# A change to a kernel

A Trainium2 kernel in raw Bass. Each change is traced through the code before it is run; then its result is given, and at the end why.

## The inputs

From the reference program:

~~~python
kernel_name = 'mk_cond_seq_d4_seqx_r4_3467d0'
~~~

The reference program's inputs, by name, type and shape:

~~~text
x: float32 [16, 256, 256]
cond_256: float32 [16, 64]
L0_cond_attn_gamma_w: float32 [256, 64]
L0_cond_attn_beta_w: float32 [256, 64]
L0_cond_W_q: float32 [256, 256]
L0_cond_W_k: float32 [256, 256]
L0_cond_W_v: float32 [256, 256]
L0_cond_W_o: float32 [256, 256]
L0_cond_attn_alpha_w: float32 [256, 64]
L0_cond_ffn_gamma_w: float32 [256, 64]
L0_cond_ffn_beta_w: float32 [256, 64]
L0_cond_gate_w: float32 [1024, 256]
L0_cond_hidden_w: float32 [1024, 256]
L0_cond_out_w: float32 [256, 1024]
L0_cond_out_b: float32 [256]
L0_cond_ffn_alpha_w: float32 [256, 64]
L1_cond_norm_w: float32 [256, 64]
L1_cond_up_w: float32 [2048, 256]
L1_cond_down_w: float32 [256, 1024]
L2_cond_Wd: float32 [128, 256]
L2_cond_bd: float32 [128]
L2_cond_Wu: float32 [256, 128]
L2_cond_bu: float32 [256]
L2_cond_Wdd: float32 [32768, 64]
L2_cond_bdd: float32 [32768]
L2_cond_Wdu: float32 [32768, 64]
L2_cond_bdu: float32 [32768]
L3_cond_weight: float32 [256]
L3_cond_bias: float32 [256]
L3_cond_lin_w: float32 [256, 64]
L3_cond_lin_b: float32 [256]
~~~

## The kernel

This version passes the check below. Parts that the changes do not touch are left out, as marked.

~~~python
from contextlib import ExitStack
import concourse.bass as bass
from concourse import mybir
F32 = mybir.dt.float32
F32R = mybir.dt.float32r
BF16 = mybir.dt.bfloat16
ALU = mybir.AluOpType
ACT = mybir.ActivationFunctionType
AX_X = mybir.AxisListType.X
P = 128
NB, T, D = 16, 256, 256
C = 64
DC = D // P
TT = T // P
H, DH = 16, 16
NPAIR = H // 2
F = 1024
FC = F // P
UC = 4
UW = F // UC
BN = 128
SLOTS = 7
NHY, HYW = 16, 2048
MAGIC = 12582912.0
EPS_RMS, EPS_LN = 1e-6, 1e-5
A_GAMMA, A_BETA, NEG_ALPHA, F_GAMMA, F_BETA, F_ALPHA, ALPHA_B, L1_SCALE, OFFSET = range(9)
NPAR = 9
class Batch:
    def __init__(self, i, off=0):
        self.i, self.off = i, off
    def of(self, mul, add=0):
        return self.i * mul + (self.off * mul + add)
    def follows(self):
        return not isinstance(self.i, int) or self.i + self.off > 0
class Count:
    def __init__(self, sem, per=1):
        self.sem, self.per = sem, per
    def at(self, batch, k=None, back=0):
        return batch.of(self.per, (self.per if k is None else k) - back * self.per)
def known(eng, value):
    if not isinstance(value, int):
        eng.compute_val(value)
    return value
def build(nc, xT, condT, w_cond, w_qkvT, w_oT, w_ghT, w_outT, out_b, w_upT, w_downT,
          w_hyper, head_rows, adapt_w, adapt_b, bd, bu, ln_w, ln_b, lin_b, ident_in, out):
    with ExitStack() as ctx:
        def sb(name, shape, dt=F32, stack=ctx):
            return stack.enter_context(nc.sbuf_tensor(name, shape, dt))
        def sem(name, per=1):
            return Count(ctx.enter_context(nc.semaphore(name)), per)
        bank = [ctx.enter_context(nc.psum_tensor(f"bank{i}", [P, 512], F32)) for i in range(8)]
        def halves(i):
            return bank[i][:].rearrange("p (a n) -> p a n", a=2)
        q_dram = nc.dram_tensor("q_dram", [H * DH, 2, T], F32, kind="Internal").ap()
        k_dram = nc.dram_tensor("k_dram", [H * DH, 2, T], F32, kind="Internal").ap()
        cond_dram = nc.dram_tensor("cond_dram", [NB, P, NPAR * DC], F32, kind="Internal").ap()
        delta_dram = nc.dram_tensor("delta_dram", [NHY * HYW // 512, 2 * NB, 512], F32, kind="Internal").ap()
# ... lines 58 to 132 left out
        NRAW = len(raw)
# ... lines 134 to 143 left out
        gelu_g = sb("gelu_g", [P, 2, UW])
        act_u = sb("act_u", [P, TT, F])
        q_max = sb("q_max", [P, TT])
        q_clip = sb("q_clip", [P, TT])
        q_scale = sb("q_scale", [P, TT])
        q_back = sb("q_back", [P, TT])
        q_int = sb("q_int", [P, F], BF16)
        q_T = sb("q_T", [P, TT, FC, P], BF16)
        mlp_y = sb("mlp_y", [P, TT, D])
        x3 = sb("x3", [P, DC, T])
        adapt = sb("adapt", [P, 512])
        adapt_h = sb("adapt_h", [P, T])
        xc = sb("xc", [P, DC, T])
        sq4 = adapt[:].rearrange("p (c t) -> p c t", c=DC)
        y4 = sb("y4", [P, T])
        x_in_dma, x_res_dma = sem("x_in_dma", 32), sem("x_res_dma", 32)
        qk_dram_w, stack_dma = sem("qk_dram_w", 32), sem("stack_dma", 16 * 14)
        max_dma = sem("max_dma", 32)
        par_f_dma, adapt_dma, out_dma = sem("par_f_dma", 16), sem("adapt_dma", 64), sem("out_dma", 16)
        n1_act, n1_pe, n1_dve = sem("n1_act", 3), sem("n1_pe"), sem("n1_dve", 6)
        n2_act, n2_pe, n2_dve, n2_hi = sem("n2_act", 3), sem("n2_pe"), sem("n2_dve", 7), sem("n2_hi")
        n3_act, n3_pe, n3_dve, n3_hi = sem("n3_act", 3), sem("n3_pe"), sem("n3_dve", 7), sem("n3_hi")
        n4_act, n4_pe, n4_dve = sem("n4_act", 2), sem("n4_pe", 2), sem("n4_dve", 5)
        q_mm, k_mm, v_mm = sem("q_mm"), sem("k_mm"), sem("v_mm", TT)
        qk_hi, qk_lo, v_ready = sem("qk_hi", 2), sem("qk_lo", 2), sem("v_ready", 2)
        max_mm, max_red = sem("max_mm", 16), sem("max_red", 16)
        max_t, max_row = sem("max_t"), sem("max_row")
        s_mm, s_exp, pv_mm = sem("s_mm", 16), sem("s_exp", 16), sem("pv_mm", 4)
        den_act, o_dve = sem("den_act", 4), sem("o_dve", 16)
        wo_mm, x1_dve = sem("wo_mm"), sem("x1_dve", 2)
        g_mm, g_silu, g_dve, g_hi, g_lo = (sem(n, FC) for n in ("g_mm", "g_silu", "g_dve", "g_hi", "g_lo"))
        fo_mm, x2_dve = sem("fo_mm", FC), sem("x2_dve", 4)
        u_mm, u_gelu, u_dve = sem("u_mm", 8), sem("u_gelu", 8), sem("u_dve", 8)
        q_dve, qT_mm, qT_dve = sem("q_dve", 14), sem("qT_mm", 2), sem("qT_dve", 2)
        d_mm, y_dve, yT_mm, x3_dve, x2_cp = sem("d_mm", TT), sem("y_dve", 2), sem("yT_mm"), sem("x3_dve"), sem("x2_cp")
        adapt_w_ready, ad_mm, ad_h, au_mm, x4_dve = (sem("adapt_w_ready"), sem("ad_mm"), sem("ad_h"), sem("au_mm"),
                                                     sem("x4_dve", 2))
        y4_ln, x5_pool = sem("y4_ln"), sem("x5_pool", 4)
        cond_in, vec_in, small_in, qkv_in, wo_in = sem("cond_in"), sem("vec_in"), sem("small_in"), sem("qkv_in"), sem("wo_in")
        raw_in = [sem(f"raw_in{i}") for i in range(NRAW)]
        down_in, cond_mm, cond_out, init_dma = sem("down_in"), sem("cond_mm"), sem("cond_out"), sem("init_dma")
        blank, consts, init_dve, init_pool = sem("blank"), sem("consts"), sem("init_dve"), sem("init_pool")
        par_ready = sem("par_ready")
        tanh_act, table, ternary, abs_mm = sem("tanh_act"), sem("table"), sem("ternary"), sem("abs_mm")
        w_hi, w_lo = sem("w_hi"), sem("w_lo")
        hyper_in = [sem(f"hyper_in{i}") for i in range(4)]
        hyper_mm, hyper_ev, hyper_ev_dve = sem("hyper_mm"), sem("hyper_ev"), sem("hyper_ev_dve")
        hyper_out = [sem(f"hyper_out{i}") for i in range(4)]
        TABLE = 9 + 3 * DC
        HYPER_DVE = range(7, 11)
        TERNARY = 4 + 3 * 4
        def rows(t):
            return t.rearrange("(c p) t -> p c t", p=P)
        def bat(b):
            return b.of(1)
        def batch_of(tensor, b):
            return tensor[bass.ds(bat(b), 1)].rearrange("o a b -> (o a) b")
        def hyper_store(eng, n):
            eng.dma_start(delta_dram[4 * n:4 * n + 4].rearrange("g r n -> (g r) n"), hyper_s[:, n % 4, :])\
                .then_inc(hyper_out[n % 4].sem, 16)
        def whole(eng, run):
            run(Batch(0), None, None, Batch(1))
            run(Batch(1), Batch(0), None, Batch(2))
            run(Batch(2), Batch(1), Batch(0), Batch(3))
            with eng.Fori(3, NB - 1) as i:
                run(Batch(i), Batch(i, -1), Batch(i, -2), Batch(i, 1))
            run(Batch(NB - 1), Batch(NB - 2), Batch(NB - 3), None)
            run(None, Batch(NB - 1), Batch(NB - 2), None)
            run(None, None, Batch(NB - 1), None)
        def starts(b):
            return b is not None and not b.follows()
        with nc.Block() as block:
            @block.sync
            def _(sp):
                def load_x(b):
                    if b.follows():
                        sp.wait_ge(n1_dve.sem, n1_dve.at(b, back=1))
                    sp.dma_start(x_in[:], rows(batch_of(xT, b))).then_inc(x_in_dma.sem, 16)
                    sp.dma_start(par_a1[:].rearrange("p k c -> p (k c)"),
                                 batch_of(cond_dram, b)[:, A_GAMMA * DC:(A_BETA + 1) * DC]).then_inc(x_in_dma.sem, 16)
                def stack_qk(b):
                    for x, dram in enumerate((q_dram, k_dram)):
                        hi_value = known(sp, qk_hi.at(b, x + 1))
                        lo_value = known(sp, qk_lo.at(b, x + 1))
                        if b.follows():
                            left_value = known(sp, stack_dma.at(b, back=1))
                            sp.wait_ge(stack_dma.sem, left_value)
                        sp.wait_ge(qk_hi.sem, hi_value)
                        sp.wait_ge(qk_lo.sem, lo_value)
                        sp.dma_start(dram.rearrange("(t p) l n -> p t (l n)", p=P),
                                     qk_split[:, x].rearrange("p t l n -> p t (l n)").bitcast(F32)).then_inc(qk_dram_w.sem, 16)
                    if b.follows():
                        sp.wait_ge(s_mm.sem, s_mm.at(b, back=1))
                    for a in range(2):
                        sp.dma_start(q_stack[64 * a + 48:64 * a + 49, :, :].bitcast(F32), zero_row).then_inc(stack_dma.sem, 16)
                    sp.wait_ge(qk_dram_w.sem, qk_dram_w.at(b))
                    for dram, dst, parts in ((q_dram, q_stack, (0, 1, 0)), (k_dram, k_stack, (0, 0, 1))):
                        for a in range(2):
                            for c, part in enumerate(parts):
# ... lines 243 to 256 left out
                def run(a, f, g, nxt):
                    if nxt:
                        load_x(nxt)
                    if a:
                        load_res(a)
                    if f:
                        if f.follows():
                            sp.wait_ge(n3_dve.sem, n3_dve.at(f, back=1))
                        sp.dma_start(par_f[:].rearrange("p k c -> p (k c)"),
                                     batch_of(cond_dram, f)[:, F_ALPHA * DC:(L1_SCALE + 1) * DC]).then_inc(par_f_dma.sem, 16)
                    if g:
                        if starts(g):
                            for s in range(4):
                                sp.wait_ge(hyper_out[s].sem, 16 * NHY // 4)
                            sp.wait_ge(hyper_mm.sem, NHY)
                        else:
                            adapt_value = known(sp, au_mm.at(g, back=1))
                            par_value = known(sp, x5_pool.at(g, back=1))
                            sp.wait_ge(au_mm.sem, adapt_value)
                            sp.wait_ge(x5_pool.sem, par_value)
                        for c in range(DC):
                            sp.dma_start(adapt[:, c * BN:(c + 1) * BN],
                                         delta_dram[:, bass.ds(bat(g), 1), :][c * P // 4:(c + 1) * P // 4]
                                         .rearrange("m o (q n) -> m (o q) n", n=BN)).then_inc(adapt_dma.sem, 16)
                        sp.dma_start(adapt[:, 256:512],
                                     delta_dram[:, bass.ds(g.of(1, NB), 1), :][0:P // 2]
                                     .rearrange("m o (q n) -> m (o q) n", n=D)).then_inc(adapt_dma.sem, 16)
                        sp.dma_start(par_g[:], batch_of(cond_dram, g)[:, OFFSET * DC:(OFFSET + 1) * DC])\
                            .then_inc(adapt_dma.sem, 16)
                    if a:
                        row_value = known(sp, max_row.at(a))
                        mm_value = known(sp, max_mm.at(a))
                        sp.wait_ge(max_row.sem, row_value)
                        sp.wait_ge(max_mm.sem, mm_value)
                        for par in range(2):
                            sp.dma_start(q_stack[64 * par + 48:64 * par + 49, :, :].bitcast(F32),
                                         max_rows[NPAIR * par:NPAIR * (par + 1), :].bitcast(F32)).then_inc(max_dma.sem, 16)
                    if starts(a):
                        for n in HYPER_DVE:
                            sp.wait_ge(hyper_ev_dve.sem, n - HYPER_DVE[0] + 1)
                            hyper_store(sp, n)
                    if nxt:
                        stack_qk(nxt)
                    if g:
                        sp.wait_ge(x5_pool.sem, x5_pool.at(g))
                        sp.dma_start(rows(batch_of(out, g)), xc[:]).then_inc(out_dma.sem, 16)
# ... lines 303 to 307 left out
                sp.dma_start(cond_w, w_cond).then_inc(cond_in.sem, 16)
                sp.dma_start(w_qkv[:], w_qkvT.rearrange("(c p) n -> p c n", p=P)).then_inc(qkv_in.sem, 16)
                for dst, src in ((ln_w_c[:], ln_w), (lin_b_c, lin_b), (ln_b_c, ln_b), (out_b_c, out_b)):
                    sp.dma_start(dst, src).then_inc(vec_in.sem, 16)
# ... lines 312 to 318 left out
                for dst, src in ((ident, ident_in), (rows_of, head_rows), (bd_c, bd), (bu_c, bu), (adapt_base, adapt_w), (adapt_bias, adapt_b)):
                    sp.dma_start(dst[:], src).then_inc(small_in.sem, 16)
                sp.dma_start(w_o[:], w_oT.rearrange("(c p) n -> p c n", p=P)).then_inc(wo_in.sem, 16)
                sp.wait_ge(init_dma.sem, 32)
                stack_qk(Batch(0))
                sp.wait_ge(table.sem, TABLE - 1)
                sp.dma_start(cond_dram.rearrange("b p k -> p b k"),
                             par_t[:].rearrange("p b k c -> p b (k c)")).then_inc(cond_out.sem, 16)
                sp.wait_ge(cond_out.sem, 16)
                whole(sp, run)
                sp.wait_ge(out_dma.sem, 16 * NB)
            @block.gpsimd
            def _(pool):
                def layer_out(b):
                    pool.wait_ge(adapt_dma.sem, adapt_dma.at(b))
                    pool.wait_ge(n4_dve.sem, n4_dve.at(b))
                    pool.tensor_tensor(xc[:], xc[:], y4[:].rearrange("p (o t) -> p o t", o=1).broadcast_to([P, DC, T]), ALU.mult)\
                        .then_inc(x5_pool.sem, 1)
                    pool.wait_ge(x5_pool.sem, x5_pool.at(b, 1))
                    pool.tensor_tensor(pool_idle, pool_idle, pool_idle, ALU.mult).then_inc(x5_pool.sem, 1)
                    for c in range(DC):
                        pool.tensor_scalar(xc[:, c, :], xc[:, c, :], neg_w2[:, c:c + 1], par_g[:, c:c + 1], ALU.mult, ALU.add)\
                            .then_inc(x5_pool.sem, 1)
                def run(a, f, g, nxt):
                    if f:
                        for c in range(FC):
                            pool.wait_ge(g_hi.sem, g_hi.at(f, c + 1))
                            if f.follows() or c > 2:
                                pool.wait_ge(fo_mm.sem, fo_mm.at(f, c - 2))
                            pool.tensor_tensor(act_lo[:, c % 3, :], act_f[:, c % 2, :], act_hi[:, c % 3, :].bitcast(F32),
                                               ALU.subtract).then_inc(g_lo.sem, 1)
                    if g:
                        if starts(g):
                            pool.wait_ge(table.sem, TABLE)
                            pool.wait_ge(consts.sem, 6)
                            pool.wait_ge(init_pool.sem, 1)
                        pool.wait_ge(adapt_dma.sem, adapt_dma.at(g))
                        pool.tensor_tensor(adapt[:], adapt[:], adapt_base[:], ALU.add).then_inc(adapt_w_ready.sem, 1)
                        layer_out(g)
                def hyper_load(n):
                    if n >= 4:
                        pool.wait_ge(hyper_mm.sem, n - 3)
                    pool.dma_start(hyper[:, n % 4, :], w_hyper[:, n * HYW:(n + 1) * HYW]).then_inc(hyper_in[n % 4].sem, 16)
                def low_part(n):
                    _, hi, lo = raw[n]
                    pool.wait_ge(w_hi.sem, n + 1)
                    pool.tensor_tensor(lo, w_raw[:, n, :], hi.bitcast(F32), ALU.subtract).then_inc(w_lo.sem, 1)
                pool.memset(pool_idle, 0.0).then_inc(init_pool.sem, 1)
                pool.memset(k_stack[:].bitcast(F32), 0.0).then_inc(init_pool.sem, 1)
                pool.wait_ge(qkv_in.sem, 16)
                for n in range(3):
                    hyper_load(n)
                pool.wait_ge(stack_dma.sem, stack_dma.at(Batch(0)))
                hyper_load(3)
                for n in range(4, NHY):
                    hyper_load(n)
                    if n == 6:
                        low_part(0)
                    if n == 8:
                        low_part(1)
                    if n == 12:
                        low_part(2)
                low_part(3)
                low_part(4)
                whole(pool, run)
            @block.tensor
            def _(pe):
                def mean(at, src):
                    for c in range(DC):
                        mm = pe.matmul(at, mean_w[:], src[:, c, :], start=(c == 0), stop=(c == DC - 1))
                    return mm
                def norm_a(b):
                    pe.wait_ge(n1_act.sem, n1_act.at(b, 1))
                    mean(bank[4][:, 0:T], h1).then_inc(n1_pe.sem, 1)
                def project_qk(b):
                    pe.wait_ge(n1_dve.sem, n1_dve.at(b))
                    if b.follows():
                        pe.wait_ge(s_exp.sem, s_exp.at(b, back=1))
                    for x, done in ((0, q_mm), (1, k_mm)):
                        for t in range(2):
                            for c in range(DC):
                                mm = pe.matmul(halves(x)[:, t, :], w_qkv[:, c, x * D + t * P:x * D + (t + 1) * P], h1[:, c, :],
                                               start=(c == 0), stop=(c == DC - 1))
                        mm.then_inc(done.sem, 1)
                def project_v(b, t):
                    if t == 0 and b.follows():
                        pe.wait_ge(o_dve.sem, o_dve.at(b, 5, back=1))
                    for c in range(DC):
                        mm = pe.matmul(halves(2)[:, t, :], h1[:, c, t * P:(t + 1) * P], w_qkv[:, c, 2 * D:3 * D],
                                       start=(c == 0), stop=(c == DC - 1))
                    mm.then_inc(v_mm.sem, 1)
                def max_scores(b, n):
                    pair, qt = n // 2, n % 2
                    if n == 0:
                        pe.wait_ge(stack_dma.sem, stack_dma.at(b))
                    if n == 0:
                        pe.wait_ge(qk_lo.sem, qk_lo.at(b, 1))
                    if n == 1:
                        pe.wait_ge(qk_lo.sem, qk_lo.at(b, 2))
                    if n == 2:
                        pe.wait_ge(v_ready.sem, v_ready.at(b))
                    if n >= 3:
                        pe.wait_ge(max_red.sem, max_red.at(b, n - 2))
                    pe.matmul(bank[n % 3][:], q_stack[:, pair, qt * P:(qt + 1) * P],
                              k_stack[:, 2 * pair:2 * pair + 2, :], start=True, stop=True).then_inc(max_mm.sem, 1)
                def max_turn(b):
                    pe.wait_ge(max_red.sem, max_red.at(b))
                    for t in range(TT):
                        mm = pe.transpose(bank[0][0:H, t * P:(t + 1) * P], neg_max[:, t].rearrange("p a m -> p (a m)"), ident[:])
                    mm.then_inc(max_t.sem, 1)
                def scores(b, h):
                    if h == 0:
                        pe.wait_ge(max_dma.sem, max_dma.at(b))
                        pe.wait_ge(max_row.sem, max_row.at(b))
                    if h >= 2:
                        pe.wait_ge(s_exp.sem, s_exp.at(b, h - 1))
                    for k in range(TT):
                        mm = pe.matmul(halves(h % 2)[:, k, :], k_stack[:, h, k * P:(k + 1) * P], q_stack[:, h // 2, :],
                                       start=True, stop=True)
                    mm.then_inc(s_mm.sem, 1)
# ... lines 439 to 454 left out
                def norm_f(b):
                    pe.wait_ge(n2_act.sem, n2_act.at(b, 1))
                    if b.follows():
                        pe.wait_ge(g_dve.sem, g_dve.at(b, back=1))
                    mean(bank[4][:, 0:T], h2[:]).then_inc(n2_pe.sem, 1)
# ... lines 460 to 474 left out
                def ffn_out(b, c):
                    pe.wait_ge(g_lo.sem, g_lo.at(b, c + 1))
                    if c == 0:
                        pe.wait_ge(x1_dve.sem, x1_dve.at(b))
                    for m in range(DC):
                        for n, (w, h) in enumerate(((fo_hi, act_hi), (fo_lo, act_hi), (fo_hi, act_lo))):
                            mm = pe.matmul(halves(3)[:, m, :], w[:, c, m * P:(m + 1) * P], h[:, c % 3, :],
                                           start=(c == 0 and m == 0 and n == 0), stop=(c == FC - 1 and n == 2),
                                           skip_group_check=True)
                    mm.then_inc(fo_mm.sem, 1)
                def norm_g(b):
                    pe.wait_ge(n3_act.sem, n3_act.at(b, 1))
                    mean(bank[5][:, 0:T], h3[:]).then_inc(n3_pe.sem, 1)
                def up(b, n):
                    t, c = n // UC, n % UC
                    if n == 0:
                        pe.wait_ge(n3_dve.sem, n3_dve.at(b))
                        pe.wait_ge(n3_hi.sem, n3_hi.at(b))
                        if b.follows():
                            pe.wait_ge(n4_dve.sem, n4_dve.at(b, 2, back=1))
                    if n == 1 and b.follows():
                        pe.wait_ge(n4_dve.sem, n4_dve.at(b, 5, back=1))
                    if n >= 2:
# ... lines 498 to 515 left out
                def mlp_down(b, t):
                    pe.wait_ge(u_dve.sem, u_dve.at(b))
                    pe.wait_ge(qT_dve.sem, qT_dve.at(b))
                    for c in range(FC):
                        mm = pe.matmul(halves(7)[:, t, :], q_T[:, t, c, :], down[:, c, :], start=(c == 0), stop=(c == FC - 1))
                    mm.then_inc(d_mm.sem, 1)
# ... lines 522 to 533 left out
                def adapter_up(b):
                    pe.wait_ge(ad_h.sem, ad_h.at(b))
                    for m in range(DC):
                        mm = pe.matmul(halves(6)[:, m, :], adapt[:, 256 + m * P:256 + (m + 1) * P], adapt_h[:], start=True, stop=True)
                    mm.then_inc(au_mm.sem, 1)
                def ln_mean(b):
                    pe.wait_ge(x4_dve.sem, x4_dve.at(b))
                    mean(bank[7][:, 0:T], x3).then_inc(n4_pe.sem, 1)
                def ln_var(b):
                    pe.wait_ge(n4_act.sem, n4_act.at(b, 1))
                    mean(bank[6][:, 0:T], sq4).then_inc(n4_pe.sem, 1)
                def by_act(n):
                    return n if n < HYPER_DVE[0] else n - len(HYPER_DVE)
                def hyper_product(n):
                    pe.wait_ge(hyper_in[n % 4].sem, 16 * (n // 4 + 1))
                    if n >= 2:
                        if n - 2 in HYPER_DVE:
                            pe.wait_ge(hyper_ev_dve.sem, n - 2 - HYPER_DVE[0] + 1)
                        else:
                            pe.wait_ge(hyper_ev.sem, by_act(n - 2) + 1)
                    for j in range(4):
                        mm = pe.matmul(bank[6 + n % 2][32 * j:32 * j + 32, :], cond_t[:],
                                       hyper[:, n % 4, j * 512:(j + 1) * 512], start=True, stop=True,
                                       tile_position=(0, 32 * j))
                    mm.then_inc(hyper_mm.sem, 1)
                def run(a, f, g, nxt):
                    if starts(f):
                        pe.wait_ge(abs_mm.sem, 1)
                        pe.wait_ge(ternary.sem, TERNARY)
                        pe.wait_ge(w_hi.sem, NRAW)
                        pe.wait_ge(w_lo.sem, NRAW)
                        pe.wait_ge(hyper_ev.sem, NHY - len(HYPER_DVE))
                        pe.wait_ge(hyper_ev_dve.sem, len(HYPER_DVE))
                        pe.wait_ge(small_in.sem, 16 * 6)
                    for c in range(FC + 2):
                        if f and c < FC:
                            gate(f, c)
                        if g and c == 1:
                            q_turn(g, 0)
                        if g and c == 6:
                            q_turn(g, 1)
                        if a and c < FC:
                            max_scores(a, 2 * c)
                            max_scores(a, 2 * c + 1)
                        if a and c == FC:
                            if starts(a):
                                pe.wait_ge(small_in.sem, 16 * 6)
                            max_turn(a)
                        if nxt and c == FC:
                            if f:
                                pe.wait_ge(g_dve.sem, g_dve.at(f, 7))
                            norm_a(nxt)
                        if f and c >= 2:
                            ffn_out(f, c - 2)
                        if starts(a) and c in (1, 3, 5, 7):
                            hyper_product(3 + c // 2)
                    if g:
                        mlp_down(g, 0)
                    if a:
                        scores(a, 0)
                        scores(a, 1)
                    if g:
                        mlp_down(g, 1)
                    if f:
                        norm_g(f)
                    if a:
                        scores(a, 2)
                        scores(a, 3)
                    for t in range(4):
                        if g and t < 3:
                            (y_turn, adapter_down, adapter_up)[t](g)
                        if a:
                            if t < 3:
                                scores(a, 4 * t + 4)
                                scores(a, 4 * t + 5)
                            if t == 2 and f:
                                pe.wait_ge(x2_dve.sem, x2_dve.at(f, DC))
                            attend(a, t)
                            if t < 3:
                                scores(a, 4 * t + 6)
                                scores(a, 4 * t + 7)
                        if starts(a):
                            hyper_product(7 + t)
                    if nxt:
                        project_qk(nxt)
                    if g:
                        ln_mean(g)
                    if starts(a):
                        hyper_product(11)
                    if a:
                        if starts(a):
                            pe.wait_ge(wo_in.sem, 16)
                        project(a)
                    if g:
                        ln_var(g)
                    if nxt:
                        project_v(nxt, 0)
                    if a:
                        norm_f(a)
                    if nxt:
                        project_v(nxt, 1)
                    if starts(a):
                        for n in range(12, NHY):
                            hyper_product(n)
                    if f:
                        for n in range(8):
                            up(f, n)
                pe.wait_ge(consts.sem, 4)
                norm_a(Batch(0))
                def cond_products(kinds, to):
                    for m in kinds:
                        for c in range(DC):
                            mm = pe.matmul(to[:, (m * DC + c) * NB:(m * DC + c + 1) * NB],
                                           cond_w[:, m * D + c * P:m * D + (c + 1) * P], cond_t[0:C, 0:NB],
                                           start=True, stop=True)
                    mm.then_inc(cond_mm.sem, 1)
                pe.wait_ge(cond_in.sem, 48)
                cond_products((0, 1), bank[3])
                pe.wait_ge(qkv_in.sem, 16)
                project_qk(Batch(0))
                project_v(Batch(0), 0)
                project_v(Batch(0), 1)
                cond_products(range(2, 8), bank[5])
                for n in range(3):
                    hyper_product(n)
                pe.wait_ge(table.sem, TABLE - 1)
                pe.wait_ge(ternary.sem, 1)
                pe.matmul(bank[5][:, 0:1], ones[:], w_abs, start=True, stop=True).then_inc(abs_mm.sem, 1)
                whole(pe, run)
            @block.scalar
            def _(act):
                def square(dst, src, count):
                    act.activation(dst, src, ACT.Square).then_inc(count.sem, 1)
                def guess(y, bank_n, eps, count, b, k):
                    act.activation(y[:], bank[bank_n][:, 0:T], ACT.Ln, bias=eps).then_inc(count.sem, 1)
                    act.wait_ge(count.sem, count.at(b, k))
                    act.activation(y[:], y[:], ACT.Exp, scale=-0.5).then_inc(count.sem, 1)
                def square_a(b):
                    act.wait_ge(x_in_dma.sem, x_in_dma.at(b))
                    if b.follows():
                        act.wait_ge(v_mm.sem, v_mm.at(b, back=1))
                    square(h1[:], x_in[:], n1_act)
                def guess_a(b):
                    act.wait_ge(n1_pe.sem, n1_pe.at(b))
                    if b.follows():
                        act.wait_ge(n1_dve.sem, n1_dve.at(b, back=1))
                    guess(y1, 4, eps_rms, n1_act, b, 2)
                def split_qk(b):
                    if b.follows():
                        act.wait_ge(pv_mm.sem, pv_mm.at(b, back=1))
                    for x, done in ((0, q_mm), (1, k_mm)):
                        act.wait_ge(done.sem, done.at(b))
                        act.activation(qk_split[:, x, :, 0, :], halves(x), ACT.Copy).then_inc(qk_hi.sem, 1)
                def copy_v(b):
                    act.wait_ge(v_mm.sem, v_mm.at(b))
                    to = v_aug[:].rearrange("p k h w -> p (k h) w").rearrange("p (c a j) w -> p c a j w", a=2, j=4)
                    at = bank[2][:].rearrange("p (c a j r) -> p c a j r", a=2, j=4, r=DH)
                    for a in range(2):
                        act.activation(to[:, :, a, :, DH * a:DH * (a + 1)], at[:, :, a], ACT.Copy).then_inc(v_ready.sem, 1)
                def max_row_out(b):
                    act.wait_ge(max_t.sem, max_t.at(b))
                    if b.follows():
                        act.wait_ge(max_dma.sem, max_dma.at(b, back=1))
                    act.activation(max_rows, bank[0][0:H, 0:T], ACT.Copy).then_inc(max_row.sem, 1)
                def exps(b, h):
                    act.wait_ge(s_mm.sem, s_mm.at(b, h + 1))
                    if h == 0:
                        act.wait_ge(qk_dram_w.sem, qk_dram_w.at(b))
                    if h >= SLOTS:
                        act.wait_ge(pv_mm.sem, pv_mm.at(b, (h - SLOTS) // 4 + 1))
                    act.activation(probs[:, h % SLOTS], halves(h % 2), ACT.Exp, scale=float(H / D) ** 0.5).then_inc(s_exp.sem, 1)
                def den_guess(b, u):
                    act.wait_ge(o_dve.sem, o_dve.at(b, 8 * u + 3))
                    act.activation(den_y[:], den[:], ACT.Ln).then_inc(den_act.sem, 1)
                    act.wait_ge(den_act.sem, den_act.at(b, 2 * u + 1))
                    act.activation(den_y[:], den_y[:], ACT.Exp, scale=-1.0).then_inc(den_act.sem, 1)
# ... lines 710 to 715 left out
                def guess_f(b):
                    act.wait_ge(n2_pe.sem, n2_pe.at(b))
                    guess(y2, 4, eps_rms, n2_act, b, 2)
                def hi_f(b):
                    act.wait_ge(n2_dve.sem, n2_dve.at(b, 6))
                    if b.follows():
                        act.wait_ge(g_mm.sem, g_mm.at(b, back=1))
                    act.activation(h2_hi[:], h2[:], ACT.Copy).then_inc(n2_hi.sem, 1)
                def silu(b, c):
                    act.wait_ge(g_mm.sem, g_mm.at(b, c + 1))
                    if b.follows() or c > 1:
                        act.wait_ge(g_dve.sem, g_dve.at(b, c - 1))
                    act.activation(silu_g[:, c % 2, :], halves(4 + c % 2)[:, 0, :], ACT.Silu).then_inc(g_silu.sem, 1)
                def act_high(b, c):
                    act.wait_ge(g_dve.sem, g_dve.at(b, c + 1))
                    if b.follows() or c > 2:
                        act.wait_ge(fo_mm.sem, fo_mm.at(b, c - 2))
                    act.activation(act_hi[:, c % 3, :], act_f[:, c % 2, :], ACT.Copy).then_inc(g_hi.sem, 1)
                def square_g(b):
                    act.wait_ge(x2_dve.sem, x2_dve.at(b))
                    if b.follows():
                        act.wait_ge(n3_hi.sem, n3_hi.at(b, back=1))
                        act.wait_ge(n3_dve.sem, n3_dve.at(b, back=1))
                    square(h3[:], x2_new[:], n3_act)
                def guess_g(b):
                    act.wait_ge(n3_pe.sem, n3_pe.at(b))
                    guess(y3, 5, eps_rms, n3_act, b, 2)
                def keep_x2(b):
                    act.wait_ge(x2_dve.sem, x2_dve.at(b))
                    if b.follows():
                        act.wait_ge(x3_dve.sem, x3_dve.at(b, back=1))
                    act.activation(x2[:], x2_new[:], ACT.Copy).then_inc(x2_cp.sem, 1)
                def hi_g(b):
                    act.wait_ge(n3_dve.sem, n3_dve.at(b, 6))
                    if b.follows():
                        act.wait_ge(u_mm.sem, u_mm.at(b, back=1))
                    act.activation(h3_hi[:], h3[:], ACT.Copy).then_inc(n3_hi.sem, 1)
                def gelu(b, n):
                    act.wait_ge(u_mm.sem, u_mm.at(b, n + 1))
                    if b.follows() or n > 1:
                        act.wait_ge(u_dve.sem, u_dve.at(b, n - 1))
                    act.activation(gelu_g[:, n % 2, :], halves(7 - n % 2)[:, 1, :], ACT.Gelu).then_inc(u_gelu.sem, 1)
                def square_x(b):
                    act.wait_ge(n4_dve.sem, n4_dve.at(b, 2))
                    square(sq4, xc[:], n4_act)
                def guess_x(b):
                    act.wait_ge(n4_pe.sem, n4_pe.at(b))
                    if b.follows():
                        act.wait_ge(x5_pool.sem, x5_pool.at(b, 1, back=1))
                    act.activation(y4[:], bank[6][:, 0:T], ACT.Ln, bias=eps_ln).then_inc(y4_ln.sem, 1)
                    act.wait_ge(y4_ln.sem, y4_ln.at(b))
                    act.activation(y4[:], y4[:], ACT.Exp, scale=-0.5).then_inc(n4_act.sem, 1)
                def hyper_out_piece(n):
                    act.wait_ge(hyper_mm.sem, n + 1)
                    if n >= 4:
                        act.wait_ge(hyper_out[n % 4].sem, 16 * (n // 4))
                    act.activation(hyper_s[:, n % 4, :], bank[6 + n % 2][:], ACT.Copy, scale=0.1).then_inc(hyper_ev.sem, 1)
                    act.wait_ge(hyper_ev.sem, (n if n < HYPER_DVE[0] else n - len(HYPER_DVE)) + 1)
                    hyper_store(act, n)
                def raw_load(n):
                    src, dst = raw[n][0], w_raw[:, n, :]
                    if len(src.shape) == 3:
                        dst = dst.rearrange("p (c n) -> p c n", n=D)
                    act.dma_start(dst, src).then_inc(raw_in[n].sem, 16)
                def high_part(n):
                    act.wait_ge(raw_in[n].sem, 16)
                    if n >= 3:
                        act.wait_ge(cond_mm.sem, 2)
                        act.wait_ge(ternary.sem, TERNARY)
                    act.activation(raw[n][1], w_raw[:, n, :], ACT.Copy).then_inc(w_hi.sem, 1)
                def run(a, f, g, nxt):
                    if starts(a):
                        act.wait_ge(stack_dma.sem, stack_dma.at(a))
                        for n in range(NRAW):
                            raw_load(n)
                        for n in range(3, 7):
                            hyper_out_piece(n)
                            if n > 4:
                                high_part(n - 5)
                    if starts(f):
                        for s in range(4):
                            act.wait_ge(hyper_out[s].sem, 16 * NHY // 4)
                    if f:
                        act.preload_act_table_set("silu_and_others")
                    for c in range(FC + 1):
                        if f and c < FC:
                            silu(f, c)
                        if nxt and c == 1:
                            square_a(nxt)
                        if f and c >= 1:
                            act_high(f, c - 1)
                    if a:
                        max_row_out(a)
                    act.preload_act_table_set("natural_log_exp_and_others")
                    if nxt:
                        guess_a(nxt)
                    if f:
                        square_g(f)
                    for t in range(4):
                        for h in range(4 * t, 4 * t + 4):
                            if a:
                                exps(a, h)
                            if f and h == 3:
                                guess_g(f)
                            if f and h == 9:
                                hi_g(f)
                    if a:
                        den_guess(a, 0)
                    if f:
                        keep_x2(f)
                    if a:
                        den_guess(a, 1)
                    if nxt:
                        split_qk(nxt)
                    if starts(a):
                        hyper_out_piece(11)
                        high_part(2)
                    if g:
                        square_x(g)
                    if a:
                        square_f(a)
                    if g:
                        guess_x(g)
                    if a:
                        guess_f(a)
                    if f:
                        act.preload_act_table_set("gelu_and_others")
                    for n in range(8):
                        if f:
                            gelu(f, n)
                        if nxt and n == 1:
                            copy_v(nxt)
                        if a and n == 2:
                            hi_f(a)
                    if starts(a):
                        for n in range(12, NHY):
                            hyper_out_piece(n)
                        high_part(3)
                        high_part(4)
                act.preload_act_table_set("natural_log_exp_and_others")
                act.wait_ge(x_in_dma.sem, 32)
                square(h1[:], x_in[:], n1_act)
                act.wait_ge(consts.sem, 4)
                guess_a(Batch(0))
                split_qk(Batch(0))
                act.wait_ge(init_dve.sem, 4)
                copy_v(Batch(0))
                act.wait_ge(cond_mm.sem, 2)
                act.wait_ge(vec_in.sem, 64)
                for c in range(DC):
                    act.activation(tanh_t[:, c, :], bank[5][:, (14 + c) * NB:(15 + c) * NB], ACT.Tanh,
                                   bias=lin_b_c[:, c:c + 1]).then_inc(tanh_act.sem, 1)
                act.preload_act_table_set("natural_log_exp_and_others")
                for n in range(3):
                    hyper_out_piece(n)
                whole(act, run)
            @block.vector
            def _(dve):
                def newton(b, y, n, eps, count, k):
                    v = bank[n][:, 0:T]
                    dve.scalar_tensor_tensor(v, v, eps, y[:], ALU.add, ALU.mult).then_inc(count.sem, 1)
                    dve.wait_ge(count.sem, count.at(b, k + 1))
                    dve.tensor_tensor(v, v, y[:], ALU.mult).then_inc(count.sem, 1)
                    dve.wait_ge(count.sem, count.at(b, k + 2))
                    dve.scalar_tensor_tensor(y[:], v, 3.0, y[:], ALU.subtract, ALU.mult).then_inc(count.sem, 1)
                    dve.wait_ge(count.sem, count.at(b, k + 3))
                def wide(y):
                    return y[:].rearrange("p (o t) -> p o t", o=1).broadcast_to([P, DC, T])
                def norm_a(b):
                    dve.wait_ge(n1_act.sem, n1_act.at(b))
                    newton(b, y1, 4, EPS_RMS, n1_dve, 0)
                    dve.tensor_tensor(h1[:], x_in[:], wide(y1), ALU.mult).then_inc(n1_dve.sem, 1)
                    dve.wait_ge(n1_dve.sem, n1_dve.at(b, 4))
                    for c in range(DC):
                        dve.tensor_scalar(h1[:, c, :], h1[:, c, :], par_a1[:, 0, c:c + 1], par_a1[:, 1, c:c + 1],
                                          ALU.mult, ALU.add).then_inc(n1_dve.sem, 1)
                def low_qk(b):
                    for x in range(2):
                        dve.wait_ge(qk_hi.sem, qk_hi.at(b, x + 1))
                        dve.tensor_tensor(qk_split[:, x, :, 1, :], halves(x), qk_split[:, x, :, 0, :].bitcast(F32), ALU.subtract)\
                            .then_inc(qk_lo.sem, 1)
                def row_max(b, n):
                    pair, qt = n // 2, n % 2
                    dve.wait_ge(max_mm.sem, max_mm.at(b, n + 1))
                    if n == 0:
                        if b.follows():
                            dve.wait_ge(max_t.sem, max_t.at(b, back=1))
                    dve.tensor_reduce(neg_max[:, qt, :, pair:pair + 1].rearrange("p a o -> p (a o)"), halves(n % 3), AX_X, ALU.max,
                                      negate=True).then_inc(max_red.sem, 1)
                def normalise(b, u):
                    k = 8 * u
                    even, odd = rows_of[:, 0:1], rows_of[:, 1:2]
                    tile, num = halves(2 + u), o_norm[:, u, :]
                    dve.wait_ge(pv_mm.sem, pv_mm.at(b, 2 * u + 2))
                    if u == 1:
                        dve.wait_ge(o_dve.sem, o_dve.at(b, 8))
                    if u == 0 and b.follows():
                        dve.wait_ge(wo_mm.sem, wo_mm.at(b, back=1))
                        dve.wait_ge(o_dve.sem, o_dve.at(b, back=1))
                    dve.tensor_scalar(den_raw[:], tile[:, 0, :], odd, None, ALU.mult).then_inc(o_dve.sem, 1)
                    dve.wait_ge(o_dve.sem, o_dve.at(b, k + 1))
                    dve.scalar_tensor_tensor(den_raw[:], tile[:, 1, :], even, den_raw[:], ALU.mult, ALU.add).then_inc(o_dve.sem, 1)
                    dve.wait_ge(o_dve.sem, o_dve.at(b, k + 2))
# ... lines 919 to 940 left out
                def norm_f(b):
                    dve.wait_ge(n2_act.sem, n2_act.at(b))
                    newton(b, y2, 4, EPS_RMS, n2_dve, 0)
# ... lines 944 to 949 left out
                def low_f(b):
                    dve.wait_ge(n2_hi.sem, n2_hi.at(b))
                    if b.follows():
                        dve.wait_ge(g_mm.sem, g_mm.at(b, back=1))
                    dve.tensor_tensor(h2_lo[:], h2[:], h2_hi[:].bitcast(F32), ALU.subtract).then_inc(n2_dve.sem, 1)
# ... lines 955 to 980 left out
                def low_g(b):
                    dve.wait_ge(n3_hi.sem, n3_hi.at(b))
                    if b.follows():
                        dve.wait_ge(u_mm.sem, u_mm.at(b, back=1))
                    dve.tensor_tensor(h3_lo[:], h3[:], h3_hi[:].bitcast(F32), ALU.subtract).then_inc(n3_dve.sem, 1)
                def gated_u(b, n):
                    dve.wait_ge(u_gelu.sem, u_gelu.at(b, n + 1))
                    t, c = n // UC, n % UC
                    if c == 0 and b.follows():
                        dve.wait_ge(q_dve.sem, q_dve.at(b, 7 * t + 7, back=1))
                    dve.tensor_tensor(act_u[:, t, c * UW:(c + 1) * UW], halves(7 - n % 2)[:, 0, :], gelu_g[:, n % 2, :],
                                      ALU.mult).then_inc(u_dve.sem, 1)
                def quantise_max(b, t):
                    dve.wait_ge(u_dve.sem, u_dve.at(b, UC * t + UC))
                    m = slice(t, t + 1)
                    dve.tensor_reduce(q_max[:, m], act_u[:, t], AX_X, ALU.max, apply_absolute_value=True).then_inc(q_dve.sem, 1)
# ... lines 997 to 1008 left out
                def quantise_round(b, t):
                    m, k = slice(t, t + 1), 7 * t
                    dve.wait_ge(q_dve.sem, q_dve.at(b, k + 5))
                    dve.tensor_scalar(act_u[:, t], act_u[:, t], q_scale[:, m], MAGIC, ALU.mult, ALU.add).then_inc(q_dve.sem, 1)
                def quantise_int(b, t):
                    dve.wait_ge(q_dve.sem, q_dve.at(b, 7 * t + 6))
                    if t == 1:
                        dve.wait_ge(qT_mm.sem, qT_mm.at(b, 1))
                    if t == 0 and b.follows():
                        dve.wait_ge(qT_mm.sem, qT_mm.at(b, back=1))
                    dve.tensor_scalar(q_int[:], act_u[:, t], MAGIC, 127.0, ALU.subtract, ALU.min).then_inc(q_dve.sem, 1)
# ... lines 1020 to 1039 left out
                def relu(b):
                    dve.wait_ge(ad_mm.sem, ad_mm.at(b))
                    if b.follows():
                        dve.wait_ge(au_mm.sem, au_mm.at(b, back=1))
                    dve.tensor_scalar(adapt_h[:], bank[7][:, 0:T], bd_c[:], 0.0, ALU.add, ALU.max).then_inc(ad_h.sem, 1)
                def residual_4(b):
                    dve.wait_ge(au_mm.sem, au_mm.at(b))
                    for c in range(DC):
                        dve.scalar_tensor_tensor(x3[:, c, :], halves(6)[:, c, :], bu_c[:, c:c + 1], x3[:, c, :], ALU.add, ALU.add)\
                            .then_inc(x4_dve.sem, 1)
# ... lines 1050 to 1056 left out
                def layer_norm(b):
                    dve.wait_ge(n4_act.sem, n4_act.at(b))
                    newton(b, y4, 6, EPS_LN, n4_dve, 2)
                def hyper_evict(n):
                    dve.wait_ge(hyper_mm.sem, n + 1)
                    dve.wait_ge(hyper_out[n % 4].sem, 16 * (n // 4))
                    dve.tensor_scalar(hyper_s[:, n % 4, :], bank[6 + n % 2][:], 0.1, None, ALU.mult).then_inc(hyper_ev_dve.sem, 1)
                def run(a, f, g, nxt):
# ... lines 1065 to 1067 left out
                    for c in range(FC):
                        if f and c < FC - 1:
                            gated(f, c)
                        if a:
                            row_max(a, 2 * c)
                        if f and c == FC - 1:
                            gated(f, c)
                        if a:
                            row_max(a, 2 * c + 1)
                        if g and 1 <= c <= 4:
                            quantise[c - 1](g, 1)
                        if g and c == 2:
                            q_turned(g, 0)
                    if g:
# ... lines 1082 to 1094 left out
                    if starts(a):
                        for n in HYPER_DVE[:2]:
                            hyper_evict(n)
                    if a:
                        normalise(a, 0)
                    if starts(a):
                        for n in HYPER_DVE[2:]:
                            hyper_evict(n)
                    if f:
# ... lines 1104 to 1120 left out
                    for n in range(8):
                        if f:
                            gated_u(f, n)
                            if n >= UC:
                                quantise[n - UC](f, 0)
                        if a and n == 0:
                            scaled_f(a)
                        if a and n == 2:
                            low_f(a)
                dve.memset(cond_t[:], 0.0).then_inc(blank.sem, 1)
# ... lines 1131 to 1194 left out
_OUT = (NB, D, T)
def kernel(**inputs):
# ... lines 1197 to 1203 left out
    def chunked(a):
        return a.reshape(DC, P, BN).transpose(1, 0, 2).reshape(P, DC * BN)
# ... lines 1206 to 1231 left out
    args = {k: nc.dram_tensor(k, a.shape, mybir.dt.from_np(a.dtype), kind="ExternalInput").ap() for k, a in arrays.items()}
    out = nc.dram_tensor("out", _OUT, F32, kind="ExternalOutput").ap()
# ... lines 1234 to 1237 left out
~~~

## The check

Each version is built for the chip and then run in the instruction-level simulator with its race detector on. The run must end, and the outputs must be finite and agree with the reference within bounds. A version can fail by a data race, a semaphore race, a deadlock, NaN or inf, wrong values, a read of memory that it has not written, or a refusal by the build. The simulator fills memory that was never written with NaN and refuses most reads of bytes that still belong to an earlier tile. The race detector takes semaphore waits and drains, with what follows from them, as order. Queue order serves between TensorE's matmuls and transposes, except in the row-tile case below; on another engine it does not order a compute instruction's write after an earlier compute instruction's read, whatever the distance. It also counts as data races, when nothing orders them, two engines on one PSUM bank and 32-partition quadrant, reads included; two matmuls from different row tiles of one tiling mode into one bank and quadrant; and two Pool instructions in which different Q7 cores both read or both write the same 16 partitions, the cores being counted from each operand's start partition. A wait on an engine's compute instruction covers its earlier compute instructions. Most reads of SBUF or PSUM bytes last written under another tensor's name are refused, padding included.

## Change 1, to the kernel above

~~~diff
--- before.py
+++ after.py
@@ -190,7 +190,7 @@
         hyper_mm, hyper_ev, hyper_ev_dve = sem("hyper_mm"), sem("hyper_ev"), sem("hyper_ev_dve")
         hyper_out = [sem(f"hyper_out{i}") for i in range(4)]
         TABLE = 9 + 3 * DC
-        HYPER_DVE = range(7, 11)
+        HYPER_DVE = range(5, 9)
         TERNARY = 4 + 3 * 4
         def rows(t):
             return t.rearrange("(c p) t -> p c t", p=P)
@@ -365,18 +365,15 @@
                     pool.tensor_tensor(lo, w_raw[:, n, :], hi.bitcast(F32), ALU.subtract).then_inc(w_lo.sem, 1)
                 pool.memset(pool_idle, 0.0).then_inc(init_pool.sem, 1)
                 pool.memset(k_stack[:].bitcast(F32), 0.0).then_inc(init_pool.sem, 1)
-                pool.wait_ge(qkv_in.sem, 16)
-                for n in range(3):
+                pool.wait_ge(raw_in[1].sem, 16)
+                for n in range(2):
                     hyper_load(n)
+                low_part(0)
+                low_part(1)
                 pool.wait_ge(stack_dma.sem, stack_dma.at(Batch(0)))
-                hyper_load(3)
-                for n in range(4, NHY):
+                for n in range(2, NHY):
                     hyper_load(n)
-                    if n == 6:
-                        low_part(0)
                     if n == 8:
-                        low_part(1)
-                    if n == 12:
                         low_part(2)
                 low_part(3)
                 low_part(4)
@@ -585,8 +582,8 @@
                             norm_a(nxt)
                         if f and c >= 2:
                             ffn_out(f, c - 2)
-                        if starts(a) and c in (1, 3, 5, 7):
-                            hyper_product(3 + c // 2)
+                        if starts(a) and c in (5, 7, 9):
+                            hyper_product(c // 2)
                     if g:
                         mlp_down(g, 0)
                     if a:
@@ -613,13 +610,13 @@
                                 scores(a, 4 * t + 6)
                                 scores(a, 4 * t + 7)
                         if starts(a):
-                            hyper_product(7 + t)
+                            hyper_product(5 + t)
                     if nxt:
                         project_qk(nxt)
                     if g:
                         ln_mean(g)
                     if starts(a):
-                        hyper_product(11)
+                        hyper_product(9)
                     if a:
                         if starts(a):
                             pe.wait_ge(wo_in.sem, 16)
@@ -633,7 +630,7 @@
                     if nxt:
                         project_v(nxt, 1)
                     if starts(a):
-                        for n in range(12, NHY):
+                        for n in range(10, NHY):
                             hyper_product(n)
                     if f:
                         for n in range(8):
@@ -654,7 +651,7 @@
                 project_v(Batch(0), 0)
                 project_v(Batch(0), 1)
                 cond_products(range(2, 8), bank[5])
-                for n in range(3):
+                for n in range(2):
                     hyper_product(n)
                 pe.wait_ge(table.sem, TABLE - 1)
                 pe.wait_ge(ternary.sem, 1)
@@ -786,12 +783,11 @@
                 def run(a, f, g, nxt):
                     if starts(a):
                         act.wait_ge(stack_dma.sem, stack_dma.at(a))
-                        for n in range(NRAW):
+                        for n in range(2, NRAW):
                             raw_load(n)
-                        for n in range(3, 7):
+                        for n in range(2, 5):
                             hyper_out_piece(n)
-                            if n > 4:
-                                high_part(n - 5)
+                        high_part(2)
                     if starts(f):
                         for s in range(4):
                             act.wait_ge(hyper_out[s].sem, 16 * NHY // 4)
@@ -828,8 +824,7 @@
                     if nxt:
                         split_qk(nxt)
                     if starts(a):
-                        hyper_out_piece(11)
-                        high_part(2)
+                        hyper_out_piece(9)
                     if g:
                         square_x(g)
                     if a:
@@ -848,7 +843,7 @@
                         if a and n == 2:
                             hi_f(a)
                     if starts(a):
-                        for n in range(12, NHY):
+                        for n in range(10, NHY):
                             hyper_out_piece(n)
                         high_part(3)
                         high_part(4)
@@ -857,6 +852,9 @@
                 square(h1[:], x_in[:], n1_act)
                 act.wait_ge(consts.sem, 4)
                 guess_a(Batch(0))
+                act.wait_ge(qkv_in.sem, 16)
+                raw_load(0)
+                raw_load(1)
                 split_qk(Batch(0))
                 act.wait_ge(init_dve.sem, 4)
                 copy_v(Batch(0))
@@ -866,7 +864,9 @@
                     act.activation(tanh_t[:, c, :], bank[5][:, (14 + c) * NB:(15 + c) * NB], ACT.Tanh,
                                    bias=lin_b_c[:, c:c + 1]).then_inc(tanh_act.sem, 1)
                 act.preload_act_table_set("natural_log_exp_and_others")
-                for n in range(3):
+                high_part(0)
+                high_part(1)
+                for n in range(2):
                     hyper_out_piece(n)
                 whole(act, run)
             @block.vector
~~~

### Trace

1. The diff, hunk by hunk.
- `HYPER_DVE` goes from 7..10 to 5..8. It touches `hyper_ev`, `hyper_ev_dve`, `hyper_s` slots n % 4, banks 6 and 7, and the SP stores.
- Pool: the first wait becomes `raw_in[1]`, loads 0 and 1 come first, then `low_part(0)` and `low_part(1)`. After the `stack_dma` wait come loads 2..15, with `low_part(2)` after load 8.
- PE, loop over c: products move from c = 1, 3, 5, 7 (n = 3..6) to c = 5, 7, 9 (n = 2..4).
- PE, loop over t: products 5..8 replace 7..10. Product 9 replaces 11, the tail is 10..15, and the prologue is 0 and 1.
- ACT, start of run: raw loads 2.., pieces 2, 3, 4, then `high_part(2)`. Later come piece 9 and then 10..15.
- ACT prologue: waits for `qkv_in`, `raw_load(0)` and `raw_load(1)`, then after tanh `high_part(0)`, `high_part(1)` and pieces 0 and 1.

2. Is every piece made and evicted once?
- PE: 0, 1; then c // 2 for c = 5, 7, 9 gives 2, 3, 4; then 5 + t gives 5..8; then 9; then 10..15. That is 16 products in order.
- ACT: 0, 1; 2, 3, 4; 9; 10..15, which is 12 pieces. DVE: 5, 6 and 7, 8.
- `NHY - len(HYPER_DVE)` is 12, which agrees with ACT's count.

3. Do the eviction counts match the banks?
- Product 5 waits for `hyper_ev` at 3 + 1 = 4, which is ACT piece 3. Product 7 follows piece 5 with `hyper_ev_dve` >= 1, and product 10 follows piece 8 with >= 4.
- Product 11 follows piece 9: `by_act(9) + 1` = 6, and ACT's sixth eviction is piece 9.
- Product 15 follows piece 13: 9 + 1 = 10, also right.
- Each bank is rewritten only after its previous piece is out.

4. Do the `hyper_s` slots hold?
- `hyper_evict(5)` waits for `hyper_out[1]` >= 16, which is the store of piece 1. Piece 8 needs `hyper_out[0]` >= 32, from pieces 0 and 4.
- ACT piece 9 needs `hyper_out[1]` >= 32, from pieces 1 and 5. SP stores piece 5 ahead of `stack_qk(nxt)`.
- Piece 12 needs slot 0 at 48, from pieces 0, 4 and 8.
- Each store on a slot is issued only after the previous one was waited for, so the DMA counts are unambiguous.

5. Does the prologue of Pool and ACT close a cycle?
- Pool waits for `raw_in[1]`, which ACT issues after `guess_a(Batch(0))` and `qkv_in`. It then issues loads 0 and 1 and waits for `w_hi` >= 1.
- ACT raises `w_hi` in `high_part(0)`, after tanh, which needs `cond_mm` >= 2. PE reaches that through `project_qk`, `project_v` and `cond_products`, none of which waits for Pool's low parts in the printed lines.
- Pool's `k_stack` memset stays ahead of all of this. No cycle shows here.

6. Do the early raw loads overwrite something? `w_raw` and the `raw` list are declared in left-out lines, so any aliasing with setup buffers cannot be judged. The `cond_mm` and `ternary` guard in `high_part` still covers n >= 3. `low_part(n)` waits for `w_hi` >= n + 1, and ACT keeps the order 0, 1, 2, 3, 4. This stays open and nothing rests on it.

7. Does moving a product to c = 9 fit the first run? `whole` starts with `run(Batch(0), None, None, Batch(1))`, so a = 0, f and g are None, and nxt = 1. FC is 1024 / 128 = 8, so c runs 0..9.
- PE at c = 5: product 2, `hyper_mm` reaches 3 (products 0 and 1 gave 2). It needs `hyper_in[2]` and `hyper_ev` >= 1, which is ACT piece 0.
- PE at c = 7: product 3, `hyper_mm` reaches 4.
- PE at c = 8: `max_turn(0)`, then `if nxt and c == FC:` calls `norm_a(nxt)`.
- PE at c = 9: product 4 would bring `hyper_mm` to 5.
- The old placement ended at c = 7, ahead of `norm_a(nxt)`. The new last product comes behind it.

8. What does `norm_a(Batch(1))` wait for? It has `pe.wait_ge(n1_act.sem, n1_act.at(b, 1))`, with `n1_act` at 3 per batch: 1 * 3 + 1 = 4. Batch 0 gives 3: the prologue `square(h1[:], x_in[:], n1_act)` and the two increments of `guess`. The fourth comes from `square_a(Batch(1))` on ACT.

9. Where does ACT issue `square_a(Batch(1))`? It is in `for c in range(FC + 1)` at c == 1. Ahead of that loop on the same queue stands the `starts(a)` block with `for n in range(2, 5): hyper_out_piece(n)`.
- Piece 2 waits for `hyper_mm` >= 3, met at PE c = 5.
- Piece 3 waits for `hyper_mm` >= 4, met at PE c = 7.
- Piece 4 waits for `hyper_mm` >= 5, which only product 4 at PE c = 9 gives.
- ACT therefore stands at piece 4 until PE passes c = 8, while PE stands at c = 8 until ACT passes piece 4.

10. Can another increment free either side? `hyper_mm` is raised only in `hyper_product` on PE. `n1_act` is raised in the printed lines only by `square_a`, the prologue square and `guess_a`. The next `guess_a` comes later still on ACT and needs `n1_pe`, which this very `norm_a` gives. The Trainium skill's PSUM page states that the ScalarE queue is strict FIFO, and its TensorE page says that only LDWEIGHTS is pulled ahead while MATMULs keep program order. No product can pass the blocked wait. The cycle holds on every schedule.

11. Do the other engines help or stop sooner? Pool's `hyper_load(8)` needs `hyper_mm` >= 5 and stops too. Loads 2, 3 and 4 were issued before that, since load 4 needs only 1. DVE's `hyper_evict(5)` needs `hyper_mm` >= 6, which cannot come either. SP waits for `max_row(0)`, which ACT gives after its c loop. All of these sit behind the cycle.

12. Weighing. Counts, banks and slots agree after renumbering. The unseen placement of `w_raw` is only a possible race. The certain fault is the cycle in the first run: PE in `norm_a(Batch(1))` waits for `n1_act` >= 4, and ACT in `hyper_out_piece(4)` waits for `hyper_mm` >= 5. The forecast is a deadlock.

Verdict before the run: it deadlocks (chance of passing: 2 in 100).

### Result

The version deadlocked.

~~~text
DeadlockException: Deadlock detected!
simulate(): machine quiescent with 19 timeline(s) still parked — deadlock:
  Core 0: PE waits for ACT, ACT waits for PE.
  The program has branches, so an instruction said to be still to come may never run.
  Core 0: PE is stuck at I-750 (Matmult, kernel.py:385): n1_act (Sem108) is 3 and must be >= 4. ACT I-3337 (Activation, kernel.py:663) would add 1, but comes 5 instructions after I-3329, where ACT is stuck; 11 more instructions would add to it.
  Core 0: ACT is stuck at I-3329 (EventSemaphore, just before kernel.py:769): hyper_mm (Sem193) is 4 and must 
~~~

## Trying a fix

Step 9 of the trace found this cycle: `n1_act` at 3, needing 4, is PE's wait in `norm_a(Batch(1))`. `hyper_mm` at 4 is ACT's wait in `hyper_out_piece(4)`, with its threshold cut off. Product 4 must therefore be issued before c = 8.

~~~diff
--- before.py
+++ after.py
@@ -583,6 +583,6 @@
                         if f and c >= 2:
                             ffn_out(f, c - 2)
-                        if starts(a) and c in (5, 7, 9):
-                            hyper_product(c // 2)
+                        if starts(a) and c in (3, 5, 7):
+                            hyper_product(c // 2 + 1)
                     if g:
                         mlp_down(g, 0)
~~~

Products 2, 3 and 4 now come at c = 3, 5 and 7, so `hyper_mm` reaches 5 before `norm_a(nxt)` and ACT can go on to `square_a`. Product 4 needs load 4 and ACT piece 2, and both can be reached without it. Slots, banks and counts keep their order. The remaining risk is a race that the deadlock hid, from the early raw loads or low parts, whose buffers are declared in left-out lines. Chance of passing: 82 in 100.

The patched version passed the check.

The run confirms that the cycle is gone and that the early raw loads, low parts and renumbered counts pass together; the patched version was not run on a chip. The patch cures the fault by placement and adds no wait. It gives up the change's slot c = 9 and issues products 2, 3 and 4 two steps of c earlier each: product 2's waits now stand ahead of the score products of c = 4 and 5. The "must" before the patch is too strong: moving `hyper_out_piece(4)` on ACT behind `square_a(nxt)` would break this cycle as well.

## Why change 1 failed

The rule that decides the case comes from the code: each engine's wait stands ahead of every further increment that the other waits for. Before the change ACT's early pieces were 3 to 6, and the last product that they needed stood ahead of `norm_a(nxt)`. With the skill pages' strict FIFO ScalarE queue and MATMULs kept in program order, a chip would hang too (not run).

The trace in hindsight. Step 9 decided it, with step 8's count and step 7's placement; these hold. Step 6 rested on left-out lines for `w_raw` and the `raw` list. The patched version keeps the early raw loads and the order of `high_part` and `low_part`, so for the simulator that doubt is settled. It also keeps the renumbered counts, banks and slots of steps 2 to 4. Step 11's stops on Pool, DVE and SP are consistent with the code but not named in the visible part of the message, and DVE's path there passes left-out lines of `run`, where it may already stop.

To carry over. When a change moves a producer's step later in one engine's loop, check every wait it now stands behind, and whether the engine that must satisfy that wait is itself held earlier in its queue, directly or through other engines, by a wait for the moved step.
